# A change to a kernel

A Trainium2 kernel in raw Bass. Each change is traced through the code before it is run; then its result is given, and at the end why.

## The inputs

From the reference program:

~~~python
kernel_name = 'mk_perceiver_d1_seqx_r8_75bda9'
~~~

The reference program's inputs, by name, type and shape:

~~~text
x: float32 [16, 64, 128]
ctx_1024: float32 [16, 1601, 128]
L0_xattn_ln1_g: float32 [128]
L0_xattn_ln1_b: float32 [128]
L0_xattn_ln2_g: float32 [128]
L0_xattn_ln2_b: float32 [128]
L0_xattn_Wq: float32 [128, 1024]
L0_xattn_Wkv: float32 [128, 2048]
L0_xattn_Wo: float32 [1024, 128]
L0_attn_Wq: float32 [256, 128]
L0_attn_Wk: float32 [256, 128]
L0_attn_Wv: float32 [256, 128]
L0_attn_Wo: float32 [128, 256]
L0_attn_lq1: float32 [16, 8]
L0_attn_lk1: float32 [16, 8]
L0_attn_lq2: float32 [16, 8]
L0_attn_lk2: float32 [16, 8]
L0_attn_rms_scale: float32 [16]
L0_ffn_gate_w: float32 [8, 128]
L0_ffn_gate_b: float32 [8]
L0_ffn_expert_w: float32 [8, 128, 128]
L0_ffn_expert_b: float32 [8, 128]
~~~

## The kernel

This version passes the check below. Parts that the changes do not touch are left out, as marked.

~~~python
import concourse.bass as bass
from concourse import mybir
from contextlib import ExitStack
F32 = mybir.dt.float32
F16 = mybir.dt.float16
BF16 = mybir.dt.bfloat16
ALU = mybir.AluOpType
ACT = mybir.ActivationFunctionType
AX = mybir.AxisListType
B, NQ, D = 16, 64, 128
NCTX = 1601
H, DH = 16, 64
COLS = H * NQ
# ... lines 14 to 21 stand in the diff
OSCALE = 1024.0
WMAX = 32768.0
QMAX = 64.0
NPB = 4
TB = 8
SH, SD = 16, 8
NE = 8
class Turn:
    def __init__(self, off):
        self.off = off
    def plus(self, d):
        return Turn(self.off + d)
    def times(self, per, add=0):
        return per * self.off + add
class Signal:
    def __init__(self, sem, per=1, start=0):
        self.sem, self.per, self.start = sem, per, start
    def upto(self, turn, k=0):
        return turn.plus(-self.start).times(self.per, k + 1)
# ... lines 41 to 46 left out
M_ORDER += LONG[22:24]
assert sorted(M_ORDER) == sorted(LONG + SHORT)
def some(first, count):
# ... lines 50 to 66 stand in the diff
    order = []
    for u, (early, late) in enumerate(PLAN):
        order += early + ([("ol", 0), ("ol", 1)] if u == LATENTS_AT else []) + late
    return {item: n % 2 for n, item in enumerate(order)}
BANK = bank_of_items()
# ... lines 72 to 83 stand in the diff
    with es:
        def sb(name, shape, dt=F32):
            return es.enter_context(nc.sbuf_tensor(name, shape, dt))
        def sem(name, per=1, start=0):
            return Signal(es.enter_context(nc.semaphore(name)), per, start)
        ident = sb("ident", [128, 128])
        ident16 = sb("ident16", [128, 128], F16)
        ones = sb("ones", [128, 128])
        ones16 = sb("ones16", [1, 64], F16)
# ... lines 93 to 105 left out
        q_hi = [part(2048 * p, 1024, F16) for p in range(2)]
        q_lo = [part(2048 * p + 1024, 1024, F16) for p in range(2)]
        p_hi = [part(4096 + 1024 * k, 512, F16) for k in range(NPB)]
        p_lo = [part(4608 + 1024 * k, 512, F16) for k in range(NPB)]
# ... lines 110 to 117 left out
        G_lo = sb("G_lo", [128, H, 256], F16)
        WO_hi = sb("WO_hi", [128, H, 256], F16)
        WO_lo = sb("WO_lo", [128, H, 256], F16)
        wkv_sb = WO_hi[:].rearrange("p h c -> p (h c)").bitcast(F32)
        wq_sb = WO_lo[:].rearrange("p h c -> p (h c)").bitcast(F32)[:, 0:H * DH]
        amax = sb("amax", [128, 5])
        amax_of = sb("amax_of", [1, 3])
        sigma = sb("sigma", [128, 2])
# ... lines 126 to 143 stand in the diff
        sm = sb("sm", [128, 8, 16])
        stc = sb("stc", [128, TILES, 6])
        smc = sb("smc", [128, 8, TILES])
        mhalf = sb("mhalf", [128, 16])
        mx = sb("mx", [128, 8, 4])
        m16 = sb("m16", [128, 8], F16)
        xres = raw[0][:, 0:TB, :]
# ... lines 151 to 176 left out
        S = es.enter_context(nc.psum_tensor("S", [128, 4, 512], F32))
        OA = es.enter_context(nc.psum_tensor("OA", [128, 2, 512], F32))
        WW = es.enter_context(nc.psum_tensor("WW", [128, 2, 512], F32))
        W = [WW[:, k, :] for k in range(2)]
        ld_wq, ld_wk, ld_wv, ld_wo = (sem("ld_" + n) for n in ("wq", "wk", "wv", "wo"))
        ld_lk = sem("ld_lk")
# ... lines 183 to 226 left out
        s_done = sem("s_done", UNITS)
        e_done = sem("e_done", UNITS)
        lo_done = sem("lo_done", UNITS)
# ... lines 230 to 240 stand in the diff
        den_col = sem("den_col", 16)
        den_scaled = sem("den_scaled")
        den_inv = sem("den_inv")
# ... lines 244 to 250 left out
        split_hi = sem("split_hi", GROUPS)
        split = sem("split", GROUPS)
        curT = sem("curT")
        curk = sem("curk")
        m16_done = sem("m16_done")
# ... lines 256 to 264 stand in the diff
            first, last = ctx_in[b:b + 1, 0:FULL * 128, :], ctx_in[b:b + 1, FULL * 128:NCTX, :]
            sp.dma_start(raw[p][:, 0:FULL, :],
                         first.rearrange("o (p t) d -> p (o t) d", t=FULL)).then_inc(ld_raw[p].sem, 16)
            sp.dma_start(raw[p][0:REST, FULL, :],
                         last.rearrange("o p d -> p (o d)")).then_inc(ld_raw[p].sem, 16)
# ... lines 270 to 279 left out
        def wo_slice(t, g):
            first, _ = wo_heads(g)
# ... lines 282 to 309 left out
        def stats_combine(P, n, link, half=0.5, st=st, sm=sm, scale=1.0, eps=EPS):
# ... lines 311 to 326 left out
        def raw_loaded(turn):
            return 32 * (turn.off // 2) + 32
        def landed(turn):
            return turn.times(16, 16)
        def transposes(sp, turn):
            p = turn.off % 2
            def columns(t, lo, hi):
                return t[p][:, 128 * lo:128 * hi].rearrange("q (t k) -> q t k", k=128)
            if turn.off >= 2:
                sp.wait_ge(s_done.sem, s_done.upto(turn.plus(-2), LAT))
            sp.wait_ge(split_hi.sem, split_hi.upto(turn, 1))
            sp.dma_start(columns(xT_hi, 0, 8), xk_hi[p][:, 0:8], transpose=True).then_inc(xt_first.sem, 16)
            sp.wait_ge(split_hi.sem, split_hi.upto(turn, GROUPS - 1))
# ... lines 340 to 345 stand in the diff
            sp.wait_ge(den_inv.sem, den_inv.upto(turn))
            row = inv_dram[turn.off % 2]
            sp.dma_start(row.rearrange("(p j) -> p j", j=8), rinv[:]).then_inc(inv_row.sem, 16)
            sp.wait_ge(inv_row.sem, landed(turn))
            sp.dma_start(rb[:], row.rearrange("(o n) -> o n", o=1).to_broadcast([128, COLS])).then_inc(rb_in.sem, 16)
        def denominators(eng, vec, turn):
            eng.wait_ge(oa_free.sem, oa_free.upto(turn))
            eng.wait_ge(free["ol"].sem, free["ol"].upto(turn, 1))
            vec.tensor_tensor(srow[:], o_sb[0:1, 0, :], o_sb[0:1, 1, :], ALU.add).then_inc(srow_done.sem, 1)
        def normalise_outputs(eng, vec, turn):
            for k in range(2):
                cols = slice(k * HALF, (k + 1) * HALF)
# ... lines 358 to 361 left out
        def outputs_low(eng, vec, turn):
            for k in range(2):
                cols = slice(k * HALF, (k + 1) * HALF)
# ... lines 365 to 392 left out
        ex_mm, ex_bias, ex_xb, ex_scaled, ex_summed, ex_even, ex_odd, ex_out = (
            sem("ex_" + n) for n in ("mm", "bias", "xb", "scaled", "summed", "even", "odd", "out"))
        tail_pool = sem("tail_pool")
        wt_t, wt_c = sem("wt_t"), sem("wt_c")
        lam_in, lam_exp = sem("lam_in"), sem("lam_exp")
        vb_clear = sem("vb_clear")
# ... lines 399 to 405 stand in the diff
            return {TB: (), SIDES: (TB - 2, TB - 1)}.get(n, (n - 2,) if n >= 2 else ())
        def side(n):
            return Turn(n - 1)
        def early_bank(k):
            return W[k][:, 0:128 * (4 if k == 0 else EARLY - 4)]
# ... lines 411 to 416 left out
        def early_sums(dve, k):
            if k == 0:
                wait(dve, "x1t", Turn(0))
                dve.wait_ge(ld_res.sem, 16)
                dve.wait_ge(split.sem, split.upto(LAST, GROUPS - 1))
            tiles = xres[:, 4 * k:min(4 * k + 4, EARLY), :].rearrange("p t d -> p (t d)")
            return nc.vector.tensor_tensor(tiles, early_bank(k), tiles, ALU.add)
        def early_variances(dve, link, u):
            if u == X1_AT:
# ... lines 426 to 432 stand in the diff
                    ins = nc.vector.bn_stats(st[:, t, :], xres[:, t, :])
                link(ins)
                stats_combine(128, EARLY, link).then_inc(var_rdy.sem, 1)
        def early_columns(pe):
            wait(pe, "h", Turn(0))
            for k in range(2):
                for t in range(4 * k, min(4 * k + 4, EARLY)):
                    ins = nc.tensor.transpose(W[k][:, 128 * (t % 4):128 * (t % 4) + 128], hn[:, t, :], ident[:])
            ins.then_inc(ta["ht"].sem, 1)
        def early_columns_out(act):
            wait(act, "ht", Turn(0))
            act.wait_ge(pv_done.sem, pv_done.upto(LAST.plus(-1), TILES - 1))
# ... lines 445 to 461 left out
        def ln_statistics(link, k):
# ... lines 463 to 465 left out
            nc.vector.tensor_scalar(ln[:, k, 2:3], ln[:, k, 1:2], EPS, None, ALU.add).then_inc(ta["var"].sem, 1)
# ... lines 467 to 487 left out
        def lambdas_scalar(act):
            act.wait_ge(lam_in.sem, 1)
            nc.scalar.activation(lexp[:], lsum[:], ACT.Exp).then_inc(lam_exp.sem, 1)
# ... lines 491 to 507 left out
        def small_weights_tensor(pe, g):
# ... lines 509 to 521 left out
            if g == 2:
                pe.wait_ge(free["q"].sem, free["q"].upto(Turn(0), 3))
# ... lines 524 to 543 left out
        def first(turn):
# ... lines 545 to 565 left out
        def tail_vector(dve, link):
            def maxima(t, k):
                dve.wait_ge(ta["scores"].sem, ta["scores"].upto(t, k))
                src = S[:, 2 * k:2 * k + 2, :].rearrange("p g (k m) -> p (g k) m", m=64)
                nc.vector.tensor_reduce(amx[:, 16 * k:16 * k + 16], src, AX.X, ALU.max).then_inc(ta["max"].sem, 1)
# ... lines 571 to 576 left out
            def combine(t):
# ... lines 578 to 591 left out
                nc.vector.tensor_tensor(Ob[:].rearrange("p (h d) -> p h d", h=SH), v[:, :, 0, :], v[:, :, 1, :],
                                        ALU.add).then_inc(ta["ob"].sem, 1)
# ... lines 594 to 625 left out
            def gating(g):
                lo, n = GATES[g][0], len(GATES[g])
# ... lines 628 to 636 left out
                def first_choice():
                    largest(L(0), L(1), L(2), 0, 1)
                    nc.vector.tensor_tensor(L(8), L(0), bc(G1(0), NE), ALU.subtract).then_inc(ta["gexp_in"].sem, 1)
# ... lines 640 to 752 left out
        def tail_scalar(act, outputs, latent_outputs, outputs_high, projected):
            def exp(t, k):
                act.wait_ge(ta["shifted"].sem, ta["shifted"].upto(t, k))
                e = E[t.off % 2][:, 2 * k:2 * k + 2].rearrange("p g c k n -> p (g c k n)")
                nc.scalar.activation(e, e, ACT.Exp, scale=SD ** -0.5).then_inc(ta["exp"].sem, 1)
# ... lines 758 to 773 left out
            def gate_exponentials(g):
                wait(act, "gexp_in", Turn(g))
                lo, n = GATES[g][0], len(GATES[g])
                nc.scalar.activation(lg[:, 9, lo:lo + n, :], lg[:, 8, lo:lo + n, :], ACT.Exp).then_inc(ta["gexp"].sem, 1)
# ... lines 778 to 835 left out
        def project_values(t, dst):
            for j in range(2):
                cols = hT[:, 128 * t.off + 64 * j:128 * t.off + 64 * j + 64]
# ... lines 839 to 848 left out
        def tail_tensor(pe, side_item, weigh):
            mm = nc.tensor.matmul
# ... lines 851 to 905 left out
            def side_products(n):
                wait(pe, "side0_out", side(n))
                if n == PJ_SIDE:
                    pe.wait_ge(free["pj"].sem, free["pj"].upto(LAST))
# ... lines 910 to 941 left out
            def gate_transposes(g):
# ... lines 943 to 947 left out
                for bank, at, t, n in gate_places(g):
                    for k in range(n):
# ... lines 950 to 960 stand in the diff
                t = Turn(m)
                if m > 1:
                    side_transposes(m - 1)
                if m - 1 == PJ_SIDE:
                    side_item(("pj", 0), LAST)
# ... lines 966 to 969 left out
                if m == 0:
                    pe.wait_ge(oa_free.sem, oa_free.upto(LAST))
                    pe.wait_ge(free["ol"].sem, free["ol"].upto(LAST, 1))
# ... lines 973 to 1014 left out
        def _(sp):
# ... lines 1016 to 1027 left out
            for k, v in enumerate((lq1, lk1, lq2, lk2)):
                sp.dma_start(lv[:, k, :], v.rearrange("h (o d) -> o (h d)", o=1).to_broadcast([128, 128]))\
                  .then_inc(ld_a.sem, 16)
            with nc.allow_non_contiguous_dma(reason="one scale per row"):
                for h in range(8):
                    sp.dma_start(rmsc[16 * h:16 * h + 16, :], rms_scale.rearrange("(p o) -> p o", o=1))\
                      .then_inc(ld_a.sem, 16)
            sp.dma_start(gw_sb[:], gate_w).then_inc(ld_a.sem, 16)
# ... lines 1036 to 1054 stand in the diff
            for t in range(TB):
                done = ex_odd if t % 2 else ex_even
                sp.wait_ge(done.sem, t // 2 + 1)
# ... lines 1058 to 1060 left out
        def _(dve):
# ... lines 1062 to 1066 left out
            def statistics(turn, u):
                if u == 0:
                    dve.wait_ge(ld_raw[turn.off % 2].sem, raw_loaded(turn))
# ... lines 1070 to 1075 left out
                if u == COMBINE_AT:
# ... lines 1077 to 1082 left out
                    last = stats_combine(128, TILES, step, half=-0.5, st=stc, sm=smc)
                    last.then_inc(stats_ok.sem, 1)
            def split_high(turn, g):
# ... lines 1086 to 1089 left out
                if g == 0 and turn.off > 0:
                    dve.wait_ge(normed.sem, normed.upto(turn))
                    if turn.off >= 2:
                        dve.wait_ge(pv_done.sem, pv_done.upto(turn.plus(-2), TILES - 1))
                nc.vector.tensor_copy(token_group(xk_hi, turn, g), token_group(raw, turn, g)).then_inc(split_hi.sem, 1)
# ... lines 1095 to 1116 left out
            stats_combine(128, TB, link, scale=1.0 + EPS, eps=EPS * EPS).then_inc(var_rdy.sem, 1)
# ... lines 1118 to 1128 left out
            def statistics_next(lo, hi):
                if lo == 0:
                    dve.wait_ge(ld_raw[1].sem, raw_loaded(Turn(1)))
# ... lines 1132 to 1149 left out
            nc.vector.tensor_tensor(lT_lo[:, 0:128], lat_out(0), lT_hi[:, 0:128], ALU.subtract).then_inc(lat_lo.sem, 1)
# ... lines 1151 to 1159 left out
            nc.vector.reciprocal(sigma[:, 1:2], sigma[:, 0:1]).then_inc(sigma_rdy.sem, 1)
            dve.wait_ge(lat_hi.sem, 2)
            nc.vector.tensor_tensor(lT_lo[:, 128:B * NQ], S[:, 0:2, :].rearrange("p a n -> p (a n)")[:, 128:B * NQ],
                                    lT_hi[:, 128:B * NQ], ALU.subtract).then_inc(lat_lo.sem, 1)
            for k in range(2):
                dve.wait_ge(g_hi_rdy.sem, k + 1)
                nc.vector.scalar_tensor_tensor(chunk(G_lo, k), chunk(G, k), sigma[:, 1:2], chunk(G_hi, k),
                                               ALU.mult, ALU.subtract).then_inc(g_rdy.sem, 1)
# ... lines 1168 to 1183 left out
            def queries_low(turn, c):
                dve.wait_ge(q_hi_done.sem, q_hi_done.upto(turn, c))
                cols = slice(c * HALF, (c + 1) * HALF)
                p = turn.off % 2
                nc.vector.tensor_tensor(q_lo[p][:, cols], W[BANK[("q", c)]], q_hi[p][:, cols], ALU.subtract)\
                  .then_inc(free["q"].sem, 1)
            def maxima(turn, n):
                dve.wait_ge(pe_item["m"].sem, pe_item["m"].upto(turn, n))
# ... lines 1192 to 1194 left out
                width = 512 if c < 3 else REST + NQ
                nc.vector.tensor_reduce(mx[:, r, c:c + 1], W[BANK[("m", n)]][:, 0:width], AX.X, ALU.max)\
                  .then_inc(free["m"].sem, 1)
                if n == MAXIMA - 1:
                    dve.wait_ge(free["m"].sem, free["m"].upto(turn, n))
# ... lines 1200 to 1210 stand in the diff
                    if stats:
                        statistics(b.plus(2), u)
                    for kind, k in PLAN[u][0] + PLAN[u][1]:
                        if kind == "q" and prep:
# ... lines 1215 to 1220 stand in the diff
                    if b.off == 0 and u == 4:
                        small_weights_lambda(dve, link)
                    if b.off == 0 and u == 8:
                        lambdas_vector(dve, link)
                    if b is LAST:
                        early_variances(dve, link, u)
                    if b is LAST and u == H_AT - 2:
# ... lines 1228 to 1258 left out
            nc.vector.tensor_reduce(m16[:], mx[:], AX.X, ALU.max, negate=True).then_inc(m16_done.sem, 1)
# ... lines 1260 to 1269 left out
        def _(pool):
# ... lines 1271 to 1282 left out
            nc.gpsimd.tensor_copy(ident16[:], ident[:]).then_inc(consts.sem, 1)
# ... lines 1284 to 1288 left out
            for j in range(2):
                pool.wait_ge(consts.sem, 2 + j)
                nc.gpsimd.affine_select(out=mask[64 * j:64 * j + 64, :], in_=mask[64 * j:64 * j + 64, :],
                                        compare_op=ALU.is_ge, fill=-3e38, base=0,
                                        pattern=[[-1, NQ]], channel_multiplier=1).then_inc(consts.sem, 1)
# ... lines 1294 to 1307 left out
            def split_tokens(turn):
                for g in range(GROUPS):
                    lo, hi, f = token_group(xk_lo, turn, g), token_group(xk_hi, turn, g), token_group(raw, turn, g)
                    pool.wait_ge(split_hi.sem, split_hi.upto(turn, g))
                    nc.gpsimd.tensor_tensor(lo, f, hi, ALU.subtract).then_inc(split.sem, 1)
# ... lines 1313 to 1319 stand in the diff
                    pool.wait_ge(s_done.sem, s_done.upto(turn.plus(-2), LAT))
                nc.gpsimd.tensor_copy(cT_hi[p][:], at64(lT_hi, turn))
                nc.gpsimd.tensor_copy(cT_lo[p][:], at64(lT_lo, turn)).then_inc(curT.sem, 1)
            def current_k(turn):
# ... lines 1324 to 1337 stand in the diff
                if stats:
                    inverse_deviation_ctx(b.plus(2))
                if b is LAST:
                    inverse_deviation(pool, 1)
                if post:
# ... lines 1343 to 1376 left out
            for g in range(WO_GROUPS):
                if g == 2:
                    normalise_next(6, TILES)
                pool.wait_ge(wo_hi_done.sem, g + 1)
                nc.gpsimd.tensor_tensor(wo_slice(WO_lo, g), wo32[g % 4], wo_slice(WO_hi, g), ALU.subtract)\
                  .then_inc(wo_lo_done.sem, 1)
# ... lines 1383 to 1389 stand in the diff
            slot(Turn(B - 3))
            slot(Turn(B - 2), stats=False)
            slot(LAST, prep=False, stats=False)
            tail_gpsimd(pool)
        @block.scalar
        def _(act):
            act.dma_start(wq_sb, Wq).then_inc(ld_wq.sem, 16)
            act.dma_start(wkv_sb[:, 0:H * DH], Wkv[:, 0:H * DH]).then_inc(ld_wk.sem, 16)
            def evict(n):
                act.wait_ge(pe_w.sem, n + 1)
                if n < FOLDS:
                    hp, kind = n // 2, n % 2
                    dst = (wqT[:, hp, :], wkT[:, hp, :])[kind]
# ... lines 1403 to 1406 left out
            def normalise(turn, tiles):
# ... lines 1408 to 1410 left out
                for t in tiles:
                    r = rows_of(t)
                    ins = nc.scalar.activation(x_[0:r, t, :], x_[0:r, t, :], ACT.Identity, bias=smc[0:r, 2, t:t + 1],
                                               scale=smc[0:r, 1, t:t + 1])
# ... lines 1415 to 1420 left out
            def latents_high(k):
                act.wait_ge(lat_t.sem, k + 1)
                cols = slice(0, 128) if k == 0 else slice(128, B * NQ)
                src = lat_out(0) if k == 0 else S[:, 0:2, :].rearrange("p a n -> p (a n)")[:, cols]
                nc.scalar.copy(lT_hi[:, cols], src).then_inc(lat_hi.sem, 1)
            def map_scaled(k):
                nc.scalar.activation(chunk(G, k), chunk(G, k), ACT.Copy, scale=sigma[:, 1:2]).then_inc(g_scaled.sem, 1)
# ... lines 1428 to 1434 left out
            def output_map_out(g):
# ... lines 1436 to 1442 left out
                nc.scalar.activation(wo32[g % 4].rearrange("p h c -> p (h c)"), OA[:, g % 2, :], ACT.Copy,
                                     scale=wscale[:, 0:1]).then_inc(wo_evicted.sem, 1)
                act.wait_ge(wo_evicted.sem, g + 1)
                nc.scalar.copy(wo_slice(WO_hi, g), wo32[g % 4]).then_inc(wo_hi_done.sem, 1)
            def outputs_high(turn, k):
                act.wait_ge(o_normed.sem, o_normed.upto(turn, k))
                cols = slice(k * HALF, (k + 1) * HALF)
                nc.scalar.copy(o_hi[:, :, cols], o_sb[:, :, cols]).then_inc(o_hi_done.sem, 1)
            def queries_high(turn, c):
                act.wait_ge(pe_item["q"].sem, pe_item["q"].upto(turn, c))
                p = turn.off % 2
                nc.scalar.copy(q_hi[p][:, c * HALF:(c + 1) * HALF], W[BANK[("q", c)]]).then_inc(q_hi_done.sem, 1)
            def shift_row(turn, k):
                act.wait_ge(pe_item["mt"].sem, pe_item["mt"].upto(turn, k))
# ... lines 1457 to 1474 stand in the diff
                for k in range(2):
                    nc.scalar.copy(o_sb[:, 1, k * HALF:(k + 1) * HALF], W[BANK[("ol", k)]])\
                      .then_inc(free["ol"].sem, 1)
            def projected(turn):
                act.wait_ge(pe_item["pj"].sem, pe_item["pj"].upto(turn))
                dst = attnT[:, 64 * turn.off:64 * turn.off + 64]
                nc.scalar.activation(dst, side_out(("pj", 0), turn)[:, 0:NQ], ACT.Copy, scale=wscale[:, 1:2])\
                  .then_inc(free["pj"].sem, 1)
            def side_item(item, nxt, old, prep, post):
                kind, k = item
                if kind == "q" and prep:
                    queries_high(nxt, k)
                if kind == "mt" and prep:
                    shift_row(nxt, k)
                if kind == "pj" and post:
                    projected(old)
            def slot(b, prep=True, post=True, stats=True):
                nxt, old = b.plus(1), b.plus(-1)
                for u in range(UNITS):
# ... lines 1494 to 1496 left out
                    if b.off == 0 and u == 6:
                        lambdas_scalar(act)
# ... lines 1499 to 1504 stand in the diff
                    if u == LATENTS_AT and post:
                        latent_outputs(old)
                    if u in OUTPUTS_HIGH_AT and post:
# ... lines 1508 to 1513 stand in the diff
                        queries(act, Turn(0), W[0][:, 0:256])
                        values(act, Turn(0), W[1])
                    if b is LAST and u == KEYS1_AT:
                        queries(act, Turn(1), W[0][:, 0:256])
                    if b is LAST and u == VALUES1_AT:
                        values(act, Turn(1), W[1])
                    if stats and u in NORMALISE_AT:
                        normalise(b.plus(2), NORMALISE_AT[u])
# ... lines 1522 to 1545 left out
            nc.scalar.copy(lk[0][:], lx[:]).then_inc(lk_hi_done.sem, 1)
# ... lines 1547 to 1556 left out
        def _(pe):
            mm = nc.tensor.matmul
# ... lines 1559 to 1567 left out
            for n in range(FOLDS):
                hp, kind = n // 2, n % 2
# ... lines 1570 to 1581 left out
            for n in range(FOLDS, FOLDS + H):
# ... lines 1583 to 1585 left out
                mm(fold_bank(n), wqT[r, h // 2, :], wkT[r, h // 2, :], start=True, stop=True).then_inc(pe_w.sem, 1)
            def fold_values(k):
# ... lines 1588 to 1591 left out
                for j in range(2):
                    at = H * DH + 128 * (2 * k + j)
# ... lines 1594 to 1613 left out
            def first_maxima(n):
# ... lines 1615 to 1622 left out
                rows = q_hi[0][:, 128 * r:128 * r + 128]
# ... lines 1624 to 1636 left out
            def bank_free(item, turn):
# ... lines 1638 to 1640 left out
                if bank in last_user:
                    (kind, k), t = last_user[bank]
                    pe.wait_ge(free[kind].sem, free[kind].upto(t, k))
                last_user[bank] = (item, turn)
            def side_item(item, turn):
                kind, k = item
                w, p = side_out(item, turn), turn.off % 2
                bank_free(item, turn)
                if kind == "q":
                    if k == 0:
                        pe.wait_ge(curT.sem, curT.upto(turn))
                    for j in range(8):
                        h, c, dst = 8 * (k % 2) + j, 128 * (k // 2), w[:, 64 * j:64 * j + 64]
                        mm(dst, G_hi[:, h, c:c + 128], cT_hi[p][:], start=True, stop=False)
                        mm(dst, G_hi[:, h, c:c + 128], cT_lo[p][:], start=False, stop=False)
                        ins = mm(dst, G_lo[:, h, c:c + 128], cT_hi[p][:], start=False, stop=True)
                if kind == "m":
                    r, c = M_ORDER[k]
                    if r % 4 == 0 and c in (0, 3):
                        pe.wait_ge(q_hi_done.sem, q_hi_done.upto(turn, r // 4 + (2 if c == 3 else 0)))
                    if (r, c) == (0, 0):
                        pe.wait_ge(xt_first.sem, landed(turn))
                    if (r, c) in ((0, 2), (0, 3)):
                        pe.wait_ge(xt_second.sem, landed(turn))
                    rows = q_hi[p][:, 128 * r:128 * r + 128]
                    if c < 3:
                        ins = mm(w, rows, xT_hi[p][:, 512 * c:512 * c + 512], start=True, stop=True)
                    else:
# ... lines 1669 to 1674 stand in the diff
                        ins = mm(w[0:1, 128 * j:128 * j + 128], m16[:, 4 * k + j:4 * k + j + 1], ident16[:],
                                 start=True, stop=True)
                if kind == "pj":
                    pe.wait_ge(o_split.sem, o_split.upto(turn, 1))
                    for n in range(2 * H):
                        h, c = n // 2, n % 2
                        whi, wlo = (t_[:, h, 128 * c:128 * c + 128] for t_ in (WO_hi, WO_lo))
                        ohi, olo = (t_[:, c, 64 * h:64 * h + 64] for t_ in (o_hi, o_lo))
                        mm(w[:, 0:NQ], whi, ohi, start=n == 0, stop=False)
                        mm(w[:, 0:NQ], whi, olo, start=False, stop=False)
# ... lines 1685 to 1745 stand in the diff
                        wait(pe, "kx", Turn(1))
                        side_items(PLAN[u][1])
# ... lines 1748 to 1763 stand in the diff
                        project(Turn(0), W[0])
                        project_values(Turn(0), W[1])
                    if b is LAST and u == KEYS1_AT:
                        wait(pe, "kx", Turn(0))
                        project(Turn(1), W[0])
                    if b is LAST and u == VALUES1_AT:
                        wait(pe, "vb", Turn(0))
                        project_values(Turn(1), W[1])
# ... lines 1772 to 1822 left out
        args.append(nc.dram_tensor(name, a.shape, mybir.dt.from_np(a.dtype), kind="ExternalInput").ap())
# ... lines 1824 to 1826 left out
~~~

## The check

Each version is built for the chip and then run in the instruction-level simulator with its race detector on. The run must end, and the outputs must be finite and agree with the reference within bounds. A version can fail by a data race, a semaphore race, a deadlock, NaN or inf, wrong values, a read of memory that it has not written, or a refusal by the build. The simulator fills memory that was never written with NaN and refuses most reads of bytes that still belong to an earlier tile. The race detector takes semaphore waits and drains, with what follows from them, as order. Queue order serves between TensorE's matmuls and transposes, except in the row-tile case below; on another engine it does not order a compute instruction's write after an earlier compute instruction's read, whatever the distance. It also counts as data races, when nothing orders them, two engines on one PSUM bank and 32-partition quadrant, reads included; two matmuls from different row tiles of one tiling mode into one bank and quadrant; and two Pool instructions in which different Q7 cores both read or both write the same 16 partitions, the cores being counted from each operand's start partition. A wait on an engine's compute instruction covers its earlier compute instructions. Most reads of SBUF or PSUM bytes last written under another tensor's name are refused, padding included.

## Change 1, to the kernel above

~~~diff
--- before.py
+++ after.py
@@ -14,8 +14,11 @@
 FULL = NCTX // 128
 REST = NCTX - FULL * 128
 TILES = FULL + 1
-UNITS = TILES + 1
-LAT = TILES
+UNITS = TILES
+LAT = TILES - 1
+KEPT = REST - 1
+LEFT = FULL * 128 + KEPT
+assert KEPT + NQ == 128
 HALF = COLS // 2
 GROUPS = 4
 EPS = 1e-5
@@ -50,17 +53,16 @@
     return [("m", n) for n in range(first, first + count)]
 PLAN = [([], []),
         ([], []),
-        ([], []),
-        ([("q", 0), ("q", 1)], some(0, 1)),
-        (some(1, 2), some(3, 2)),
-        ([("q", 2), ("q", 3)], some(5, 1)),
-        (some(6, 2), some(8, 2)),
-        (some(10, 2), some(12, 2)),
-        (some(14, 2), some(16, 1)),
-        (some(17, 2), some(19, 2)),
-        (some(21, 2), some(23, 1)),
-        (some(24, 2), some(26, 2)),
-        (some(28, 2), some(30, 2)),
+        ([], [("lf", 0)]),
+        ([("q", 0), ("q", 1)], some(0, 2)),
+        (some(2, 2), some(4, 2)),
+        ([("q", 2), ("q", 3)], some(6, 1) + [("lt", 0)]),
+        (some(7, 2), some(9, 2)),
+        (some(11, 2), some(13, 2)),
+        (some(15, 2), some(17, 2)),
+        (some(19, 2), some(21, 2)),
+        (some(23, 2), some(25, 2)),
+        (some(27, 2), some(29, 3)),
         ([("mt", 0), ("mt", 1)], [("pj", 0)])]
 LATENTS_AT = 1
 def bank_of_items():
@@ -72,12 +74,15 @@
 assert BANK[("ol", 0)] != BANK[("ol", 1)]
 STATS_AT = {0: range(0, 4), 1: range(4, 7), 2: range(7, 11), 3: range(11, 13)}
 COMBINE_AT = 5
-NORMALISE_AT = {6: [0], 7: [1, 2], 8: [3, 4, 5], 9: [6], 10: [7], 11: [8, 9], 12: [10, 11], 13: [12]}
+NORMALISE_AT = {6: [0], 7: [1, 2, 3], 8: [4, 5, 6], 9: [7, 8, 9], 10: [10, 11], 11: [12]}
 RECIPROCALS_AT = 6
 OUTPUTS_HIGH_AT = {10: 0, 11: 1}
+LEFT_EXP_AT, LEFT_LOW_AT, LEFT_AT = 3, 4, 10
 PREP = ("q", "m", "mt")
-def rows_of(u):
-    return 128 if u < FULL else (REST if u == FULL else NQ)
+OWN = ("lf", "lt")
+assert BANK[("pj", 0)] == 0
+def rows_of(t):
+    return 128 if t < FULL else REST
 def perceiver(nc, x, ctx_in, ln1_g, ln1_b, ln2_g, ln2_b, Wq, Wkv, Wo, aWq, aWk, aWv, aWo,
               lq1, lk1, lq2, lk2, rms_scale, gate_w, gate_b, expert_w, expert_b, out):
     es = ExitStack()
@@ -126,18 +131,24 @@
         wscale = sb("wscale", [128, 2])
         lx = sb("lx", [128, TB, D])
         lk = [sb(f"lk{k}", [128, TB, D], F16) for k in range(2)]
-        lk_odd = [sb(f"lk_odd{k}", [NQ, TB, D], F16) for k in range(2)]
+        lk_even = [sb(f"lk_even{k}", [128, TB, D], F16) for k in range(2)]
         lT_hi = sb("lT_hi", [128, B * NQ], F16)
         lT_lo = sb("lT_lo", [128, B * NQ], F16)
         cT_hi = [sb(f"cT_hi{p}", [128, NQ], F16) for p in range(2)]
         cT_lo = [sb(f"cT_lo{p}", [128, NQ], F16) for p in range(2)]
-        ck_hi = [sb(f"ck_hi{p}", [NQ, D], F16) for p in range(2)]
-        ck_lo = [sb(f"ck_lo{p}", [NQ, D], F16) for p in range(2)]
+        ck_hi = [sb(f"ck_hi{p}", [128, D], F16) for p in range(2)]
+        ck_lo = [sb(f"ck_lo{p}", [128, D], F16) for p in range(2)]
         raw = [sb(f"raw{p}", [128, TILES, D]) for p in range(2)]
         xk = [sb(f"xk{p}", [128, 2, TILES, D], F16) for p in range(2)]
         xk_hi, xk_lo = ([xk[p][:, k] for p in range(2)] for k in range(2))
-        xT_hi = [sb(f"xT_hi{p}", [128, TILES * 128], F16) for p in range(2)]
-        xT_lo = [sb(f"xT_lo{p}", [128, TILES * 128], F16) for p in range(2)]
+        xT = [sb(f"xT{p}", [128, 2, TILES * 128], F16) for p in range(2)]
+        xT_hi, xT_lo = ([xT[p][:, k] for p in range(2)] for k in range(2))
+        left_s = sb("left_s", [128, 8])
+        left_e = sb("left_e", [128, 8])
+        left_p = sb("left_p", [128, 16], F16)
+        left_pT = sb("left_pT", [16, 128], F16)
+        left_row = sb("left_row", [3, COLS], F16)
+        left_x = [sb(f"left_x{p}", [3, D], F16) for p in range(2)]
         srow = sb("srow", [1, COLS])
         attnT = sb("attnT", [128, B * NQ])
         st = sb("st", [128, 16, 6])
@@ -230,11 +241,17 @@
         pv_done = sem("pv_done", UNITS)
         oa_free = sem("oa_free")
         pe_item = {k: sem("pe_" + k, n) for k, n in
-                   (("q", 4), ("mt", 2), ("pj", 1))}
+                   (("q", 4), ("mt", 2), ("pj", 1), ("lf", 1), ("lt", 1))}
         pe_item["m"] = sem("pe_m", MAXIMA, 1)
         q_hi_done = sem("q_hi_done", 4)
         free = {"q": sem("q_lo_done", 4), "m": sem("m_reduced", MAXIMA, 1),
-                "mt": sem("m_row", 2), "ol": sem("ol_copied", 2), "pj": sem("pj_copied", 1)}
+                "mt": sem("m_row", 2), "ol": sem("ol_copied", 2), "pj": sem("pj_copied", 1),
+                "lf": sem("left_summed"), "lt": sem("left_turned")}
+        left_exp = sem("left_exp")
+        left_low = sem("left_low")
+        left_row_in = sem("left_row_in")
+        left_x_in = sem("left_x_in")
+        x1_read = sem("x1_read")
         xt_first = sem("xt_first", 16)
         xt_second = sem("xt_second", 16)
         xt_low = sem("xt_low", 16)
@@ -256,9 +273,10 @@
         srow_done = sem("srow_done")
         dve_step = sem("dve_step", 4)
         def pbuf(turn, u):
-            return (2 * (turn.off % 2) + u) % NPB
-        def score_bank(u, half):
-            return S[:, 2 * (u % 2) + half, :]
+            return turn.times(UNITS, u) % NPB
+        def score_banks(turn, u):
+            k = 2 * (turn.times(UNITS, u) % 2)
+            return S[:, k:k + 2, :]
         def load_raw(sp, turn):
             p = turn.off % 2
             b = turn.times(1)
@@ -340,6 +358,19 @@
             sp.dma_start(columns(xT_hi, 8, TILES), xk_hi[p][:, 8:TILES], transpose=True).then_inc(xt_second.sem, 16)
             sp.wait_ge(split.sem, split.upto(turn, GROUPS - 1))
             sp.dma_start(columns(xT_lo, 0, TILES), xk_lo[p][:], transpose=True).then_inc(xt_low.sem, 16)
+        def left_columns(sp, turn):
+            p = turn.off % 2
+            if turn.off >= 2:
+                sp.wait_ge(pv_done.sem, pv_done.upto(turn.plus(-2), LEFT_AT - 1))
+            sp.dma_start(left_x[p][0:2, :], xk[p][KEPT:REST, :, FULL, :]).then_inc(left_x_in.sem, 16)
+            sp.dma_start(left_x[p][2:3, :], xk_hi[p][KEPT:REST, FULL, :]).then_inc(left_x_in.sem, 16)
+        def left_rows(sp, turn):
+            sp.wait_ge(free["lt"].sem, free["lt"].upto(turn))
+            if turn.off > 0:
+                sp.wait_ge(pv_done.sem, pv_done.upto(turn.plus(-1), LEFT_AT - 1))
+            for k, first in enumerate((0, 0, 8)):
+                sp.dma_start(left_row[k:k + 1, :].rearrange("o (r n) -> o r n", n=128), left_pT[first:first + 8, :])\
+                  .then_inc(left_row_in.sem, 16)
         def inverse_rows(sp, turn):
             sp.wait_ge(srow_done.sem, srow_done.upto(turn))
             sp.dma_start(rcol[:], srow[:].rearrange("o (p j) -> o p j", j=8)).then_inc(den_col.sem, 16)
@@ -399,7 +430,7 @@
         LAST = Turn(B - 1)
         LAST_OUT = {("pj", 0): OA[:, 1, :]}
         EARLY = TB - 1
-        X1_AT, H_AT, TILE0_AT, KEYS1_AT, VALUES1_AT = 2, 8, 10, 11, 12
+        X1_AT, H_AT, TILE0_AT, KEYS1_AT, VALUES1_AT = 2, 8, 9, 10, 11
         PJ_SIDE, X1_SIDE, H_SIDE, SIDES = 2, 3, 4, TB + 1
         GATES = (range(0, 5), range(5, TB))
         def h2_tiles(n):
@@ -426,7 +457,8 @@
                 early_sums(dve, 0)
                 link(early_sums(dve, 1))
             if u == X1_AT + 1:
-                for t in range(5):
+                nc.vector.bn_stats(st[:, 0, :], xres[:, 0, :]).then_inc(x1_read.sem, 1)
+                for t in range(1, 5):
                     nc.vector.bn_stats(st[:, t, :], xres[:, t, :])
             if u == X1_AT + 2:
                 for t in range(5, EARLY):
@@ -950,11 +982,11 @@
                         ins = nc.tensor.transpose(W[bank][0:NE, at + 128 * k:at + 128 * k + 128], lg[:, 7, t + k, :],
                                                   ident[:])
                 ins.then_inc(ta["gates_t"].sem, 1)
-            pe.wait_ge(lo_done.sem, lo_done.upto(LAST, TILES - 1))
+            pe.wait_ge(lo_done.sem, lo_done.upto(LAST, LAT - 1))
             self_scores(Turn(0), 0)
             pe.wait_ge(lo_done.sem, lo_done.upto(LAST, LAT))
             self_scores(Turn(0), 1)
-            weigh(LAST, TILES - 1)
+            weigh(LAST, LAT - 1)
             wait(pe, "vb", Turn(1))
             weigh(LAST, LAT)
             for m in range(TB):
@@ -1036,19 +1068,22 @@
             sp.dma_start(gbias[:], gate_b.rearrange("(o e) -> o e", o=1).to_broadcast([128, NE])).then_inc(ld_a.sem, 16)
             sp.dma_start(eb[:], expert_b).then_inc(ld_a.sem, 16)
             transposes(sp, Turn(0))
+            left_columns(sp, Turn(0))
             load_raw(sp, Turn(2))
             sp.wait_ge(lk_done.sem, 1)
             for k in range(2):
-                sp.dma_start(lk_odd[k][:], lk[k][NQ:128]).then_inc(ld_lk.sem, 16)
+                sp.dma_start(lk_even[k][NQ:128], lk[k][0:NQ]).then_inc(ld_lk.sem, 16)
             for b in range(B):
                 if b + 1 < B:
                     transposes(sp, Turn(b + 1))
+                    left_columns(sp, Turn(b + 1))
                 if b + 3 < B:
                     load_raw(sp, Turn(b + 3))
                 if b + 3 == B:
                     sp.dma_start(xres[:], x.rearrange("(t j) q d -> (j q) t d", j=2)).then_inc(ld_res.sem, 16)
                 if b > 0:
                     inverse_rows(sp, Turn(b - 1))
+                left_rows(sp, Turn(b))
             inverse_rows(sp, LAST)
             sp.wait_ge(free["pj"].sem, free["pj"].upto(LAST))
             sp.dma_start(ew[:], expert_w.rearrange("e d o -> d e o")).then_inc(ld_ew.sem, 16)
@@ -1200,11 +1235,18 @@
                     dve.wait_ge(pe_item["mt"].sem, pe_item["mt"].upto(turn.plus(-1), 1))
                     nc.vector.tensor_reduce(m16[:], mx[:], AX.X, ALU.max, negate=True).then_inc(m16_done.sem, 1)
             def low_part(turn, u):
-                r, k = rows_of(u), pbuf(turn, u)
+                k = pbuf(turn, u)
                 dve.wait_ge(e_done.sem, e_done.upto(turn, u))
-                src = S[0:r, 2 * (u % 2):2 * (u % 2) + 2, :].rearrange("p a n -> p (a n)")
-                nc.vector.tensor_tensor(p_lo[k][0:r, :], src, p_hi[k][0:r, :], ALU.subtract)\
-                  .then_inc(lo_done.sem, 1)
+                src = score_banks(turn, u).rearrange("p a n -> p (a n)")
+                nc.vector.tensor_tensor(p_lo[k], src, p_hi[k], ALU.subtract).then_inc(lo_done.sem, 1)
+            def left_scores(turn):
+                dve.wait_ge(pe_item["lf"].sem, pe_item["lf"].upto(turn))
+                parts = W[BANK[("lf", 0)]][:, 0:32].rearrange("p (r c) -> p r c", c=4)[:, :, 0:3]
+                nc.vector.tensor_reduce(left_s[:], parts, AX.X, ALU.add).then_inc(free["lf"].sem, 1)
+            def left_low_part(turn):
+                dve.wait_ge(left_exp.sem, left_exp.upto(turn))
+                nc.vector.tensor_tensor(left_p[:, 8:16], left_e[:], left_p[:, 0:8], ALU.subtract)\
+                  .then_inc(left_low.sem, 1)
             def slot(b, prep=True, post=True, stats=True):
                 nxt = b.plus(1)
                 for u in range(UNITS):
@@ -1215,6 +1257,10 @@
                             queries_low(nxt, k)
                         if kind == "m" and prep:
                             maxima(nxt, k)
+                        if kind == "lf":
+                            left_scores(b)
+                    if u == LEFT_LOW_AT:
+                        left_low_part(b)
                     if u == RECIPROCALS_AT and post:
                         reciprocals(dve, b.plus(-1))
                     low_part(b, u)
@@ -1313,7 +1359,7 @@
             def at64(t, turn):
                 return t[:, 64 * turn.off:64 * turn.off + 64]
             def at_batch(k, turn):
-                return lk_odd[k][:, turn.off // 2, :] if turn.off % 2 else lk[k][0:NQ, turn.off // 2, :]
+                return (lk if turn.off % 2 else lk_even)[k][NQ:128, turn.off // 2, :]
             def current_T(turn):
                 p = turn.off % 2
                 if turn.off >= 2:
@@ -1324,14 +1370,18 @@
                 p = turn.off % 2
                 if turn.off >= 2:
                     pool.wait_ge(pv_done.sem, pv_done.upto(turn.plus(-2), LAT))
-                if turn.off == 1:
+                if turn.off == 0:
                     pool.wait_ge(ld_lk.sem, 32)
-                nc.gpsimd.tensor_copy(ck_hi[p][:], at_batch(0, turn))
-                nc.gpsimd.tensor_copy(ck_lo[p][:], at_batch(1, turn)).then_inc(curk.sem, 1)
+                pool.wait_ge(split.sem, split.upto(turn if turn.off else Turn(1), GROUPS - 1))
+                nc.gpsimd.tensor_copy(ck_hi[p][NQ:128], at_batch(0, turn))
+                nc.gpsimd.tensor_copy(ck_lo[p][NQ:128], at_batch(1, turn)).then_inc(curk.sem, 1)
+                pool.wait_ge(curk.sem, curk.upto(turn))
             def slot(b, prep=True, post=True, stats=True):
                 if prep:
                     current_T(b.plus(1))
                     split_tokens(b.plus(1))
+                    if b.off == 0:
+                        current_k(b)
                     current_k(b.plus(1))
                 if post:
                     denominators(pool, nc.gpsimd, b.plus(-1))
@@ -1383,7 +1433,6 @@
             pool.wait_ge(lk_hi_done.sem, 1)
             nc.gpsimd.tensor_tensor(lk[1][:], lx[:], lk[0][:], ALU.subtract).then_inc(lk_done.sem, 1)
             pool.wait_ge(lk_done.sem, 1)
-            current_k(Turn(0))
             slot(Turn(0), post=False)
             for b in range(1, B - 3):
                 slot(Turn(b))
@@ -1457,18 +1506,26 @@
                 nc.scalar.copy(q_hi[turn.off % 2][0:1, k * HALF:(k + 1) * HALF], W[BANK[("mt", k)]][0:1, :])\
                   .then_inc(free["mt"].sem, 1)
             def exponentials_high(turn, u):
-                r, k = rows_of(u), pbuf(turn, u)
+                k = pbuf(turn, u)
                 act.wait_ge(s_done.sem, s_done.upto(turn, u))
                 if not (turn.off == 0 and u < NPB):
                     act.wait_ge(pv_done.sem, pv_done.upto(turn, u - NPB))
-                src = S[0:r, 2 * (u % 2):2 * (u % 2) + 2, :].rearrange("p a n -> p (a n)")
-                nc.scalar.activation(p_hi[k][0:r, :], src, ACT.Exp, scale=sigma[0:r, 0:1])
+                src = score_banks(turn, u).rearrange("p a n -> p (a n)")
+                nc.scalar.activation(p_hi[k], src, ACT.Exp, scale=sigma[:, 0:1])
             def exponentials_full(turn, u):
-                r = rows_of(u)
-                src = S[0:r, 2 * (u % 2):2 * (u % 2) + 2, :].rearrange("p a n -> p (a n)")
-                nc.scalar.activation(src, src, ACT.Exp, scale=sigma[0:r, 0:1]).then_inc(e_done.sem, 1)
+                src = score_banks(turn, u).rearrange("p a n -> p (a n)")
+                nc.scalar.activation(src, src, ACT.Exp, scale=sigma[:, 0:1]).then_inc(e_done.sem, 1)
+            def left_exponentials(turn):
+                act.wait_ge(free["lf"].sem, free["lf"].upto(turn))
+                nc.scalar.activation(left_p[:, 0:8], left_s[:], ACT.Exp, scale=sigma[:, 0:1])
+                nc.scalar.activation(left_e[:], left_s[:], ACT.Exp, scale=sigma[:, 0:1]).then_inc(left_exp.sem, 1)
+            def left_turned(turn):
+                act.wait_ge(pe_item["lt"].sem, pe_item["lt"].upto(turn))
+                if turn.off > 0:
+                    act.wait_ge(left_row_in.sem, turn.times(48))
+                nc.scalar.copy(left_pT[:], W[BANK[("lt", 0)]][0:16, 0:128]).then_inc(free["lt"].sem, 1)
             def outputs(turn):
-                act.wait_ge(pv_done.sem, pv_done.upto(turn, TILES - 1))
+                act.wait_ge(pv_done.sem, pv_done.upto(turn, LAT))
                 nc.scalar.copy(o_sb[:, 0, :], OA[:].rearrange("p a n -> p (a n)")).then_inc(oa_free.sem, 1)
             def latent_outputs(turn):
                 act.wait_ge(pv_done.sem, pv_done.upto(turn, LAT))
@@ -1499,6 +1556,8 @@
                     exponentials_high(b, u)
                     for item in early:
                         side_item(item, nxt, old, prep, post)
+                    if u == LEFT_EXP_AT:
+                        left_exponentials(b)
                     exponentials_full(b, u)
                     if u == 0 and post:
                         outputs(old)
@@ -1508,6 +1567,8 @@
                         outputs_high(old, OUTPUTS_HIGH_AT[u])
                     for item in late:
                         side_item(item, nxt, old, prep, post)
+                        if item[0] == "lt":
+                            left_turned(b)
                     if b is LAST and u == H_AT:
                         early_columns_out(act)
                     if b is LAST and u == TILE0_AT:
@@ -1669,6 +1730,17 @@
                         mm(w[:, 0:REST], rows, xT_hi[p][:, 1536:1536 + REST], start=True, stop=True)
                         ins = mm(w[:, REST:REST + NQ], q_hi[p][:, COLS + 128 * r:COLS + 128 * r + 128], cT_hi[p][:],
                                  start=True, stop=True)
+                if kind == "lf":
+                    for r in range(8):
+                        rows = slice(128 * r, 128 * r + 128)
+                        mm(w[:, 4 * r:4 * r + 2], q_hi[p][:, rows], xT[p][:, :, LEFT], start=True, stop=True)
+                        ins = mm(w[:, 4 * r + 2:4 * r + 3], q_lo[p][:, rows], xT_hi[p][:, LEFT:LEFT + 1],
+                                 start=True, stop=True)
+                if kind == "lt":
+                    pe.wait_ge(left_low.sem, left_low.upto(turn))
+                    if turn is LAST:
+                        pe.wait_ge(x1_read.sem, 1)
+                    ins = mm(w[0:16, 0:128], left_p[:], ident16[:], start=True, stop=True)
                 if kind == "mt":
                     pe.wait_ge(m16_done.sem, m16_done.upto(turn))
                     for j in range(4):
@@ -1685,61 +1757,84 @@
                         ins = mm(w[:, 0:NQ], wlo, ohi, start=False, stop=n == 2 * H - 1)
                 ins.then_inc(pe_item[kind].sem, 1)
             def scores(turn, u):
-                p, r = turn.off % 2, rows_of(u)
+                p = turn.off % 2
                 if not (turn.off == 0 and u < 2):
                     pe.wait_ge(lo_done.sem, lo_done.upto(turn, u - 2))
                 if u == 0:
                     pe.wait_ge(free["mt"].sem, free["mt"].upto(turn, 1))
                     pe.wait_ge(free["q"].sem, free["q"].upto(turn, 3))
                     pe.wait_ge(xt_low.sem, landed(turn))
+                banks = score_banks(turn, u)
                 if u < LAT:
-                    hi, lo, qc = xT_hi[p][:, 128 * u:128 * u + r], xT_lo[p][:, 128 * u:128 * u + r], 0
+                    at = slice(128 * u, 128 * u + 128)
+                    keys_of = [(slice(0, 128), xT_hi[p][:, at], xT_lo[p][:, at], 0)]
                 else:
-                    hi, lo, qc = cT_hi[p][:], cT_lo[p][:], COLS
-                cols = [slice(qc + HALF * k, qc + HALF * k + HALF) for k in range(2)]
+                    at = slice(128 * u, 128 * u + KEPT)
+                    keys_of = [(slice(0, KEPT), xT_hi[p][:, at], xT_lo[p][:, at], 0),
+                               (slice(KEPT, 128), cT_hi[p][:], cT_lo[p][:], COLS)]
+                def cols(first, k):
+                    return slice(first + HALF * k, first + HALF * k + HALF)
                 for k in range(2):
-                    mm(score_bank(u, k)[0:r], hi, q_hi[p][:, cols[k]], start=True, stop=False)
+                    for r, hi, lo, qc in keys_of:
+                        mm(banks[r, k, :], hi, q_hi[p][:, cols(qc, k)], start=True, stop=False)
                 for k in range(2):
-                    mm(score_bank(u, k)[0:r], hi, q_lo[p][:, cols[k]], start=False, stop=False)
+                    for r, hi, lo, qc in keys_of:
+                        mm(banks[r, k, :], hi, q_lo[p][:, cols(qc, k)], start=False, stop=False)
                 if u == LAT:
                     for k in range(2):
-                        mm(score_bank(u, k)[0:r], ones16[:], q_hi[p][0:1, HALF * k:HALF * k + HALF],
-                           start=False, stop=False)
+                        mm(banks[KEPT:128, k, :], ones16[:], q_hi[p][0:1, cols(0, k)], start=False, stop=False)
                 for k in range(2):
-                    ins = mm(score_bank(u, k)[0:r], lo, q_hi[p][:, cols[k]], start=False, stop=True)
+                    for r, hi, lo, qc in keys_of:
+                        ins = mm(banks[r, k, :], lo, q_hi[p][:, cols(qc, k)], start=False, stop=True)
                 ins.then_inc(s_done.sem, 1)
             def weigh(turn, u):
-                p, r, kb = turn.off % 2, rows_of(u), pbuf(turn, u)
+                p, kb = turn.off % 2, pbuf(turn, u)
                 pe.wait_ge(lo_done.sem, lo_done.upto(turn, u))
                 if u == 0 and turn.off > 0:
                     pe.wait_ge(oa_free.sem, oa_free.upto(turn.plus(-1)))
+                first, last = u == 0, u == LAT
+                outs = [OA[:, k, :] for k in range(2)]
                 if u < LAT:
-                    hi, lo, first, last = xk_hi[p][0:r, u, :], xk_lo[p][0:r, u, :], u == 0, u == TILES - 1
-                    dst = [OA[:, k, :] for k in range(2)]
+                    parts = [(slice(0, 128), xk_hi[p][:, u, :], xk_lo[p][:, u, :], outs, first, last)]
                 else:
                     pe.wait_ge(curk.sem, curk.upto(turn))
-                    hi, lo, first, last = ck_hi[p][:], ck_lo[p][:], True, True
                     for k in range(2):
                         bank_free(("ol", k), turn)
-                    dst = [W[BANK[("ol", k)]] for k in range(2)]
+                    tok, own = slice(0, KEPT), slice(KEPT, 128)
+                    parts = [(tok, xk_hi[p][tok, u, :], xk_lo[p][tok, u, :], outs, first, last),
+                             (own, ck_hi[p][own], ck_lo[p][own], [W[BANK[("ol", k)]] for k in range(2)], True, True)]
                 ph, pl = p_hi[kb], p_lo[kb]
                 cols = [slice(HALF * k, HALF * k + HALF) for k in range(2)]
                 for k in range(2):
-                    mm(dst[k], hi, ph[0:r, cols[k]], start=first, stop=False)
+                    for r, hi, lo, dst, first, last in parts:
+                        mm(dst[k], hi, ph[r, cols[k]], start=first, stop=False)
                 for k in range(2):
-                    mm(dst[k], hi, pl[0:r, cols[k]], start=False, stop=False)
+                    for r, hi, lo, dst, first, last in parts:
+                        mm(dst[k], hi, pl[r, cols[k]], start=False, stop=False)
                 for k in range(2):
-                    ins = mm(dst[k], lo, ph[0:r, cols[k]], start=False, stop=last)
+                    for r, hi, lo, dst, first, last in parts:
+                        ins = mm(dst[k], lo, ph[r, cols[k]], start=False, stop=last)
                 ins.then_inc(pv_done.sem, 1)
+            def weigh_left(turn):
+                pe.wait_ge(left_x_in.sem, turn.times(32, 32))
+                pe.wait_ge(left_row_in.sem, turn.times(48, 48))
+                for k in range(2):
+                    mm(OA[:, k, :], left_x[turn.off % 2][:], left_row[:, HALF * k:HALF * k + HALF],
+                       start=False, stop=False)
             def slot(b, prep=True, post=True):
                 nxt, old = b.plus(1), b.plus(-1)
                 def side_items(items):
                     for item in items:
-                        if item[0] in PREP and prep:
-                            side_item(item, nxt)
-                        if item[0] not in PREP and post:
+                        if item[0] in OWN:
+                            side_item(item, b)
+                        elif item[0] in PREP:
+                            if prep:
+                                side_item(item, nxt)
+                        elif post:
                             side_item(item, old)
                 for u in range(UNITS):
+                    if post and u == LATENTS_AT:
+                        weigh(old, LAT)
                     scores(b, u)
                     side_items(PLAN[u][0])
                     if b is LAST and u == LAT:
@@ -1748,16 +1843,18 @@
                     if u >= 2:
                         weigh(b, u - 2)
                     elif post and u == 0:
-                        weigh(old, TILES - 1)
-                    elif post and u == LATENTS_AT:
-                        weigh(old, LAT)
+                        weigh(old, LAT - 1)
+                    if u == LEFT_AT:
+                        weigh_left(b)
                     if not (b is LAST and u == LAT):
                         side_items(PLAN[u][1])
                     if b is LAST and u == X1_AT:
                         pe.wait_ge(free["pj"].sem, free["pj"].upto(Turn(2 * EARLY - 1)))
                         pe.wait_ge(free["ol"].sem, free["ol"].upto(LAST.plus(-1), 1))
+                        pe.wait_ge(free["lf"].sem, free["lf"].upto(LAST))
                         early_x1(pe)
                     if b is LAST and u == H_AT:
+                        pe.wait_ge(free["lt"].sem, free["lt"].upto(LAST))
                         early_columns(pe)
                     if b is LAST and u == TILE0_AT:
                         wait(pe, "hcopy", Turn(0))
~~~

### Trace

1. The diff in order.
- Constants: UNITS 13, LAT 12, KEPT = 65-1 = 64, LEFT = 1536+64 = 1600.
- PLAN gains `("lf", 0)` at u=2 and `("lt", 0)` at u=5; `m` items are repacked; NORMALISE_AT changes.
- Buffers: lk_even, ck as [128, D], xT merged, left_s/e/p/pT/row/x.
- Semaphores: pe_lf, pe_lt, left_summed, left_turned, left_exp, left_low, left_row_in, left_x_in, x1_read.
- pbuf and score_banks now run on over turns.
- SP: left_columns, left_rows; lk_even loads.
- LAST-turn positions shift; bn_stats tile 0 signals x1_read; the tail uses LAT-1 and LAT.
- DVE: left_scores, left_low_part, full-height low_part.
- Pool: current_k writes rows 64:128, with new waits.
- ACT: full-height exponentials, left_exponentials, left_turned, outputs waits LAT.
- PE: lf, lt, two-part scores and weigh, weigh_left, moved `weigh(old, LAT)`.

2. Banks. The order is ol0, ol1, lf, q0, q1, m0..m5, q2, q3, m6, lt, m7..m31, mt0, mt1, pj. The index of pj is 2+1+4+32+1+2 = 42, so bank 0, and `assert BANK[("pj", 0)] == 0` holds. The `m` ranges tile 0..31 without a gap. One more maximum, m5, now precedes q2. Would it need q2? That needs c = 3 at place 5. M_ORDER's start is left out, so its place cannot be read.

3. Last unit, scores. Tokens go to partitions 0:64 and latents to 64:128 of the same two banks. Does the second `start=True` clear the first's bits? The Trainium skill's PSUM page gives the zero region as bank × quadrants written: quadrants 0-1 and 2-3 are apart. Both contractions are 128 rows, so one row tile. The `ones16` product goes only to 64:128, onto a group already started. Closed.

4. Last unit, weigh. `tok` uses rows 0:64 into OA; `own` uses rows 64:128 into W. The row tiles differ but so do the banks. The operands share start partitions: ck[64:128] with ph[64:128]. OA opens at u=0 and closes at LAT; weigh_left, at u=10 after weigh(b, 8), accumulates inside that group.

5. Buffers over turns. Unit (b,3) reuses the P buffer of (b-1,12): pv_done.upto(turn, -1) = 13b, which is weigh(old, LAT). That is issued at u=1, before scores(b,1). ACT at u=0 runs `outputs(old)`, which waits for the same weigh. Does that weigh wait for ACT beyond this point? It needs lo_done(old,12), curk(old) and the earlier pj and mt copies, all from earlier slots. No cycle.

6. Latent keys on Pool. Even batches read lk_even[64:128], loaded from lk[0:64]; odd ones read lk[64:128]. Core numbering from partition 64 differs from the full tiles, but `split` is waited before and `curk` after. For turn 0, ld_lk 32 covers both loads. Rows 0:64 of ck and lk_even are never read.

7. The left token's scores. lf writes columns 4r..4r+2 and DVE sums exactly `[:, :, 0:3]`. left_exp comes on the second exponential and covers the first. Reuse of left_s, left_p and left_e: lf(b) follows lt(b-1) on PE, and DVE waits pe_lf(b), so old readers are done. left_x rows are hi, lo, hi, and left_row rows are P hi, hi, lo: the right three products.

8. left_row_in. Three DMAs add 48 per turn. left_rows(b) follows free lt(b), and `act.wait_ge(left_row_in.sem, turn.times(48))` precedes that copy. So turn b's increments start only after 48b is complete, and PE's 48b+48 can be met only by all three. SP also waits pv_done(b-1, 9), behind weigh_left(b-1). Clean.

9. left_x_in: is it protected in the same manner? Each turn adds 2×16, and PE does `pe.wait_ge(left_x_in.sem, turn.times(32, 32))`, that is 32 for turn 0. SP issues left_columns(0) in the prologue and left_columns(1) in iteration b=0. The guard `if turn.off >= 2` is off for turn 1. Between them SP waits lk_done and, in transposes(1), split_hi(1) and split(1). None of these printed producers waits for left_x_in: the two splits work on xk[1], while left_columns(0) reads xk[0]. The only printed wait on left_x_in is weigh_left's, at u=10 of slot 0.

10. Does turn 1 really start before that wait? Slot 0 needs transposes(1) for m0, since `(r, c) == (0, 0)` or its like waits xt_first(1); those items run from u=3 on. left_columns(1) follows transposes(1) on SP with nothing further to wait for, before load_raw(3) and left_rows(0). weigh_left(0) itself waits for left_rows(0), which SP issues after left_columns(1). So turn 1's two DMAs are always issued before PE can pass its wait for 32, while turn 0's increments are not proven to have landed.

11. A middle trip, t=5. left_columns(6) waits pv_done(4, 9), which follows weigh_left(4) and proves a count of 160. PE's wait for turn 5 is 192. The 32 missing may come from left_columns(5) or from left_columns(6), issued in iteration 5 before left_rows(5). Same overlap.

12. Can the common SP queue save it? The Trainium skill's DMA page says completion is not FIFO per issuing engine, and warns that two DMAs in flight sharing one semaphore can fill each other's count. left_x has two buffers by parity, yet left_x_in is one semaphore; ld_raw is indexed by parity. The count is the direct fault.

13. Remaining places. split_high(b+2) overwrites xk[p] only after pv_done(b, 12), behind weigh_left(b), which waited for left_x_in. xT reuse waits s_done(LAT), after lf. In LAST, lt waits x1_read and early_columns waits free lt. SP reaches left_rows(b) after inverse_rows(b-1), whose reciprocals come at u=6, before u=10. No deadlock appears.

14. Weighing. The arithmetic, banks and buffers hold up. The ambiguous wait on left_x_in arises in every turn but the last, on any schedule, since SP issues the next turn's copies first. The order lines for split_high are left out, but step 10 does not need them. Forecast: a semaphore race at weigh_left's wait on left_x_in. The remaining doubt is whether the detector takes one queue's DMAs as ordered.

Verdict before the run: it fails with a semaphore race (chance of passing: 17 in 100).

### Result

The version failed with a semaphore race.

~~~text
SemaphoreRace: PE (I-6561) waits for semaphore $172 left_x_in >= 32, which can be met by SP (I-88) (incremented it to 16), SP (I-89) (incremented it to 32) and also by SP (I-101) (incremented it to 48), SP (I-102) (incremented it to 64): on hardware the wait may pass after either.
~~~

## Trying a fix

Steps 9 and 10 found this fault: PE (I-6561) is `weigh_left(Turn(0))`; SP (I-88) and (I-89) are turn 0's copies, (I-101) and (I-102) turn 1's. The repair must separate turns in flight; one `left_x_in` per parity matches the two `left_x` buffers.

~~~diff
--- before.py
+++ after.py
@@ -251,5 +251,5 @@
         left_low = sem("left_low")
         left_row_in = sem("left_row_in")
-        left_x_in = sem("left_x_in")
+        left_x_in = [sem(f"left_x_in{p}") for p in range(2)]
         x1_read = sem("x1_read")
         xt_first = sem("xt_first", 16)
@@ -363,6 +363,6 @@
             if turn.off >= 2:
                 sp.wait_ge(pv_done.sem, pv_done.upto(turn.plus(-2), LEFT_AT - 1))
-            sp.dma_start(left_x[p][0:2, :], xk[p][KEPT:REST, :, FULL, :]).then_inc(left_x_in.sem, 16)
-            sp.dma_start(left_x[p][2:3, :], xk_hi[p][KEPT:REST, FULL, :]).then_inc(left_x_in.sem, 16)
+            sp.dma_start(left_x[p][0:2, :], xk[p][KEPT:REST, :, FULL, :]).then_inc(left_x_in[p].sem, 16)
+            sp.dma_start(left_x[p][2:3, :], xk_hi[p][KEPT:REST, FULL, :]).then_inc(left_x_in[p].sem, 16)
         def left_rows(sp, turn):
             sp.wait_ge(free["lt"].sem, free["lt"].upto(turn))
@@ -1817,5 +1817,5 @@
                 ins.then_inc(pv_done.sem, 1)
             def weigh_left(turn):
-                pe.wait_ge(left_x_in.sem, turn.times(32, 32))
+                pe.wait_ge(left_x_in[turn.off % 2].sem, raw_loaded(turn))
                 pe.wait_ge(left_row_in.sem, turn.times(48, 48))
                 for k in range(2):
~~~

Per parity a turn adds 32, so `raw_loaded` gives the right count, 32 * (turn.off // 2) + 32. The copies of turn t+2 wait for `pv_done` of unit 9 of turn t, issued after `weigh_left(t)`, so their increments follow its wait. One semaphore is added. `left_row_in` is already ordered by the wait before `left_pT` is rewritten. A hidden fault in the row-tiled `weigh`, the Pool copies or the left-out lines remains possible; passing is the likelier outcome. Chance of passing: 77 in 100.

The patched version passed the check.

The passing run confirms that one `left_x_in` per parity removes the race and shows no second fault; the patched version was not run on a chip. The patch cures the fault and adds no order beyond it: both loads can still be in flight. It gives up one more semaphore and no part of the change. The printed lines show no other place to mend, since `left_row_in` is held by ACT's wait.

## Why change 1 failed

The Trainium skill's DMA page gives the rule: two DMAs in flight that share a semaphore can fill each other's count, so each in-flight slot needs its own.

Before the change these lines did not exist; the loads of `raw` had a semaphore per parity, `ld_raw[p]`.

The trace in hindsight. The forecast of a semaphore race at `weigh_left`'s wait was right. Step 9 and the issue order in step 10 decided it.

Step 14 says that the ambiguous wait "arises in every turn but the last"; `left_columns(sp, Turn(b + 1))` under `if b + 1 < B` bears that out by reading, though the message shows only turn 0's wait. Step 14's doubt, whether the detector takes one queue's DMAs as ordered, is settled for the increments on this semaphore: they are all SP's and are still reported as alternatives.

Step 2 left `m5` open because the start of M_ORDER is left out; the patched version passes with that plan.

Step 10 is false where it says that turn 1's two DMAs are "always issued before PE can pass its wait for 32". `weigh_left` waits for `left_x_in` before it waits for `left_row_in`, so the need for `left_rows(0)` does not hold back the first wait. Step 14's "on any schedule, since SP issues the next turn's copies first" rests on the same reason. The race needs only that turn 1's increments are ordered neither after that wait nor after the increments it counted.

To carry over. When DMA loads of successive turns count on one cumulative semaphore, check whether the next turn's increments are ordered after the wait for this turn's, or after the increments which that wait counts. If neither holds, the wait is ambiguous: give each buffer in flight its own semaphore, or add a wait that makes one of these orders.
